# A change to a kernel

A Trainium2 kernel in raw Bass. Each change is traced through the code before it is run; then its result is given, and at the end why.

## The inputs

From the reference program:

~~~python
kernel_name = 'mk_vit_tower_postln_d2_tok_img768_r4_7edb49'
~~~

The reference program's inputs, by name, type and shape:

~~~text
x: float32 [64, 224, 224, 3]
L0_tok_W: float32 [192, 768]
L0_tok_b: float32 [192]
L0_tok_cls_token: float32 [1, 1, 192]
L0_tok_pos_embed: float32 [1, 197, 192]
L0_attn_W_qkv: float32 [192, 576]
L0_attn_b_qkv: float32 [576]
L0_attn_W_out: float32 [192, 192]
L0_attn_b_out: float32 [192]
L0_ffn_Wg: float32 [192, 4]
L0_ffn_bg: float32 [4]
L0_ffn_W1: float32 [4, 192, 768]
L0_ffn_b1: float32 [4, 768]
L0_ffn_W2: float32 [4, 768, 192]
L0_ffn_b2: float32 [4, 192]
L1_attn_sc_token: float32 [1, 196, 192]
L1_attn_W_qkv: float32 [192, 576]
L1_attn_W_proj: float32 [192, 192]
L1_attn_b_proj: float32 [192]
L1_ffn_w1: float32 [192, 768]
L1_ffn_b1: float32 [768]
L1_ffn_w2: float32 [768, 192]
L1_ffn_b2: float32 [192]
L1_ffn_router_w: float32 [192, 3]
L1_ffn_router_b: float32 [3]
L1_ffn_w_down: float32 [3, 192, 8]
L1_ffn_w_up: float32 [3, 8, 192]
~~~

## The kernel

This version passes the check below. Parts that the changes do not touch are left out, as marked.

~~~python
import concourse.bass as bass
from concourse import mybir
from contextlib import ExitStack
F32 = mybir.dt.float32
F16 = mybir.dt.float16
U32 = mybir.dt.uint32
I32 = mybir.dt.int32
ALU = mybir.AluOpType
ACT = mybir.ActivationFunctionType
AX = mybir.AxisListType
P = 128
E = 192
# ... lines 13 to 22 left out
CT = 3
CHUNK = CT * P
EPS = 1e-5
# ... lines 26 to 39 left out
        ins = nc.tensor.matmul(out, l, r, start=first and n == 0, stop=last and n == len(pairs) - 1)
# ... lines 41 to 51 left out
def setup(nc, loads_all, consts_d, masks, ident, ident16, sem, sb, sums, scratch, fill_d, tokens):
# ... lines 53 to 58 left out
    with nc.Block() as block:
# ... lines 60 to 89 left out
        def _(dve):
# ... lines 91 to 98 left out
            nc.vector.tensor_tensor(addend[:, :, :], pos[:, :, :], tokb[:, :, :], ALU.add)
# ... lines 100 to 121 left out
def attention(nc, layer, NB, src_d, dst_d, W, masks, ident, ident16, places, order, sem, sb, pb):
# ... lines 123 to 126 left out
    vcol, ocol = slice(2 * NG * P, 2 * NG * P + E), slice(2 * NG * P + E, 2 * NG * P + 2 * E)
    scale = float(E) ** -0.5 if L0 else float(HD) ** -0.5
    qtiles = token_tiles(NT)
    NKEYS = NT if L0 else NT + NSC
    NTE = NT + 1
    U = 3 if L0 else 6
    BG = U // NG
    SETS = 2 * BG
    GT = NG * NT
    n_ = lambda s: f"a{layer}_{s}"
    xtok = [sb(n_(f"xtok{i}"), [P, 2, 256 if not L0 else E], F32) for i in range(2)]
    xsp = sb(n_("xsp"), [P, 2, 2 * E], F16)
    xs = [sb(n_(f"xs{i}"), [P, 3, NTE], F16) for i in range(2)]
    xres = [sb(n_(f"xres{i}"), [P, 2, E], F32) for i in range(2)]
    patches = [sb(n_(f"patch{i}"), [P, KD, NT], F32) for i in range(2)] if L0 else None
    ones2 = sb(n_("ones2"), [P, P], F16) if L0 else None
    ph = sb(n_("ph"), [P, KD, NT], F16) if L0 else None
    pl = sb(n_("pl"), [P, KD, NT], F16) if L0 else None
    kq = [sb(n_(f"kq{i}"), [P, 4, GT], F16) for i in range(2)]
    vaug = [sb(n_(f"v{i}"), [P, 2, HEADS, 32], F32) for i in range(2)]
    nmax = sb(n_("nmax"), [P, 2, NG * P], F16)
    probs = [[sb(n_(f"p{i}{kt}"), [P, HG, NT], F32) for kt in range(2)] for i in range(SETS)]
    osb = [sb(n_(f"o{i}"), [P, NG, NT], F32) for i in range(2)]
    rsum = sb(n_("rsum"), [P, 2, HEADS], F32)
    otok = sb(n_("otok"), [P, 2, E], F32)
    osp = sb(n_("osp"), [P, 2, 2 * E], F16)
    os = sb(n_("os"), [P, 3, NTE], F16)
# ... lines 154 to 160 stand in the diff
    settle, tick = sb(n_("settle"), [1, 5], F32), sb(n_("tick"), [1, 1], F32)
    bk_lo = sb(n_("bk_lo"), [P, NG], F32) if L0 else None
    place = None if L0 else [sb(n_(f"place{i}"), [P, 2], U32) for i in range(2)]
    if not L0:
        sctok = sb(n_("sctok"), [P, 2, E], F32)
        kqs = sb(n_("kqs"), [P, 2, GT], F16)
        vs = sb(n_("vs"), [P, 2, HEADS, 32], F32)
    FB = 4
    S = pb(n_("S"), [P, HG, 512], F32)
    F = pb(n_("F"), [P, FB, 512], F32)
    K1, K2, Q1, Q2 = range(4)
    projected = [(which, g) for g in range(NG) for which in "KQ"] if L0 else [("K", 0), ("K", 1), ("Q", 0), ("Q", 1),
                                                                             ("K", 2), ("Q", 2)]
    KQW = 1 if L0 else 2
    def part(ks, which, rows, g, t0, m):
        at = which * GT + g * NT + t0
        return ks[rows, :, :].rearrange("p a c -> p (a c)")[:, at:at + m]
    def parse(word):
        name, ahead = word[:-2], int(word[-2:])
        digits = name.lstrip("abcdefghijklmnopqrstuvwxyzTQ")
        return name[:len(name) - len(digits)], int(digits or 0), ahead
    table = {eng: [parse(word) for word in text.split()] for eng, text in order.items()}
    turns = {}
    for items in table.values():
        for kind in {x[0] for x in items}:
            when = {idx: n - ahead * len(items) for n, (x, idx, ahead) in enumerate(items) if x == kind}
            assert max(when.values()) - min(when.values()) < len(items)
# ... lines 188 to 215 left out
            used, given = [u - len(PE_jobs) for u in used], {}
            for n, (kind, idx, _) in enumerate(PE_jobs):
                size = WIDE if kind == "max" else 1
                at = min(range(FB - size + 1), key=lambda b: max(used[b:b + size]))
                given[kind, idx] = list(range(at, at + size))
                used[at:at + size] = [n] * size
        return given
    banks = banks_of_all()
    bank = lambda kind, idx=0: F[:, banks[kind, idx][0], :]
    def bank_pair(idx, m, cols):
        b = banks["max", idx][0]
        return F[0:m, b:b + WIDE, 0:cols]
    def bank_users(kind, idx, img):
        n = [x[:2] for x in PE_jobs].index((kind, idx))
        ahead, found = PE_jobs[n][2], []
        for b in banks[kind, idx]:
            for d in range(1, 4 * len(PE_jobs)):
                turn, at = divmod(n - d, len(PE_jobs))
                other, oidx, oahead = PE_jobs[at]
                back = oahead - ahead + turn
                if b in banks[other, oidx] and (not isinstance(img, int) or 0 <= img + back < NB):
                    if (other, oidx, back) not in found:
                        found.append((other, oidx, back))
                    break
        return found
    done = {kind: sem(n_(kind + "_done")) for kind in sorted(turns) if kind not in ("gather", "norm", "store", "load")}
    assert turns["pv"] == turns["oc"] == list(range(NG)) and turns["sc"] == turns["ex"] == list(range(U))
# ... lines 243 to 249 stand in the diff
    if not L0:
        ctx_loaded, ctx_split = sem(n_("ctx_loaded")), sem(n_("ctx_split"))
        ctx_pe, ctx_act, ctx_dve = sem(n_("ctx_pe")), sem(n_("ctx_act")), sem(n_("ctx_dve"))
        ctx_keys = sem(n_("ctx_keys"))
    DL = 1 if L0 else 2
    def loads_until(img, k):
        half = img // 2 if isinstance(img, int) else (img - k) // 2
        return 16 * DL * (half + 1)
    def present(t, ahead):
        return not isinstance(t, int) or 0 <= t + ahead < NB
    def run(eng, name, body):
        def one(t, i):
            for kind, idx, ahead in table[name]:
                if present(t, ahead):
                    body(kind, idx, t + ahead, (i + ahead) % 2)
        for t in range(-2, min(4, NB + 1)):
            one(t, t % 2)
        pairs = max(0, (NB - 8) // 2)
        if pairs:
            with eng.Fori(0, pairs) as pair:
                one(pair * 2 + 4, 0)
                one(pair * 2 + 5, 1)
        for t in range(4 + 2 * pairs, NB + 1):
            one(t, t % 2)
    at = lambda img, size: bass.ds(img, size) if not isinstance(img, int) else slice(img, img + size)
    even = lambda m: m + m % 2
    def three(out, ntok):
# ... lines 277 to 281 left out
    with nc.Block() as block:
# ... lines 283 to 305 left out
        def _(pe):
            pe.wait_ge(const_ready, 1)
            def halves_T(out, src, tiles):
                b16 = out[:, 0:3 * NTE // 2].bitcast(F16)
                for third in range(3):
                    for tt, (t0, m) in enumerate(tiles):
                        m = even(m)
                        ins = nc.tensor.transpose(b16[:, third * NTE + t0:third * NTE + t0 + m],
                                                  src[0:m, tt, third * P:third * P + P], ident16[0:m, 0:m])
# ... lines 315 to 330 left out
            def values(out, xv, tiles, bias):
                for tt, (t0, m) in enumerate(tiles):
                    ins = tokens_by_weights(out[0:m, tt * E:tt * E + E], xv, slice(t0, t0 + m), vcol, tt == 0, not bias)
                    if bias:
                        ins = nc.tensor.matmul(out[0:m, tt * E:tt * E + E], ones2[:, 0:m], W["bv2"][:, 0, :],
# ... lines 336 to 379 left out
            def maxima(n, k):
                which, tt, pr = max_job(n)
# ... lines 382 to 390 left out
                t0, m = qtiles[tt]
# ... lines 392 to 408 left out
            def body(kind, idx, img, k):
# ... lines 410 to 441 left out
                elif kind == "neg":
                    pe.wait_ge(done["maxr"], last("maxr", img))
                    b16 = out[:, 0:3 * NTE // 2].bitcast(F16)
                    for g in range(NG):
                        for tt, (t0, m) in enumerate(qtiles):
                            m = even(m)
                            ins = nc.tensor.transpose(b16[:, g * NTE + t0:g * NTE + t0 + m], nmax[0:m, tt, P * g:P * g + P],
# ... lines 449 to 459 left out
                else:
                    pe.wait_ge(done["os"], nth("os", 0, img))
                    for tt, (t0, m) in enumerate(qtiles):
                        ins = tokens_by_weights(out[0:m, tt * E:tt * E + E], os, slice(t0, t0 + m), ocol, tt == 0, True)
# ... lines 464 to 466 left out
        def _(act):
            def values_out(vd, out, tiles):
                for tt, (t0, m) in enumerate(tiles):
                    src = out[0:m, tt * E:tt * E + E].rearrange("p (h d) -> p h d", h=HEADS)
                    ins = nc.scalar.activation(vd[0:m, tt, :, 0:HD], src, ACT.Copy)
# ... lines 472 to 535 left out
        def _(dve):
# ... lines 537 to 545 left out
            def body(kind, idx, img, k):
                if kind == "tokr":
# ... lines 548 to 550 left out
                    ins = nc.vector.tensor_tensor(xtok[k][0:m, idx, :], bank("tok", idx)[0:m, 0:E],
                                                  W["addend"][0:m, idx, :], ALU.add)
                elif kind == "low":
                    dve.wait_ge(done["high"], nth("high", idx, img))
                    out = bank("kq", idx)[:, 0:KQW * NT].rearrange("p (g t) -> p g t", t=NT)
                    if L0:
                        which, g = of_job(idx)[0]
                        to, high, bias = (K1, K2, NG + g) if which == "K" else (Q2, Q1, g)
                        ins = nc.vector.scalar_tensor_tensor(slot(kq[k], to, g, g + 1), out, W["bqk"][:, bias:bias + 1],
                                                             slot(kq[k], high, g, g + 1), ALU.add, ALU.subtract)
# ... lines 561 to 565 left out
                elif kind == "maxr":
# ... lines 567 to 569 left out
                    which, tt, pr = max_job(idx)
                    if which == "both":
                        m = qtiles[tt][1]
                        src = bank_pair(idx, m, 2 * NT).rearrange("p h (s t) -> p h s t", s=2)
                        dst = nmax[0:m, tt, 0:2 * P].rearrange("p (s a h c) -> p a h s c", s=2, a=2, h=2)[:, pr, :, :, HD]
# ... lines 575 to 577 left out
                    else:
                        m = qtiles[tt][1]
                        src = bank_pair(idx, m, NKEYS)
                        dst = nmax[0:m, tt, P * which + 32 * WIDE * pr:P * which + 32 * WIDE * (pr + 1)].rearrange(
                            "p (h c) -> p h c", c=32)[:, :, HD]
                    with nc.allow_low_precision("a shift of the exponent, the same for all keys"):
                        ins = nc.vector.tensor_reduce(out=dst, in_=src, op=ALU.max, axis=AX.X, negate=True)
                elif kind == "qm":
                    dve.wait_ge(done["neg"], nth("neg", 0, img))
                    dve.wait_ge(done["low"], last("low", img))
                    q2 = kq[k][:, Q2, :].rearrange("p (g t) -> p g t", g=NG)
                    ins = nc.vector.tensor_tensor(q2, q2, three(bank("neg"), NT), ALU.add)
                elif kind == "dv":
                    dve.wait_ge(done["div"], nth("div", idx, img))
                    t0, m = qtiles[idx]
                    o = bank("div", idx)[0:m, 0:NG * P].rearrange("p (h c) -> p h c", h=HEADS)
                    nc.vector.reciprocal(rsum[0:m, idx, :], o[:, :, HD]).then_inc(rec_ready, 1)
                    dve.wait_ge(rec_ready, nth("dv", idx, img))
                    if turns["dv"][0] == idx:
                        wait(dve, done["osplit"], nth("osplit", 0, img - 1))
                    ins = nc.vector.tensor_tensor(otok[0:m, idx, :].rearrange("p (h d) -> p h d", h=HEADS), o[:, :, 0:HD],
                                                  rsum[0:m, idx, :].unsqueeze(2).broadcast_to([m, HEADS, HD]), ALU.mult)
                elif kind == "rr":
                    dve.wait_ge(done["oproj"], nth("oproj", 0, img))
                    dve.wait_ge(done["xres"], nth("xres", 0, img))
                    wait(dve, h_ready, 2 * img)
                    for tt, (t0, m) in enumerate(qtiles):
                        ins = nc.vector.tensor_tensor(r[0:m, tt, :], bank("oproj")[0:m, tt * E:tt * E + E],
                                                      xres[k][0:m, tt, :], ALU.add)
                elif kind == "st":
                    dve.wait_ge(done["rr"], nth("rr", 0, img))
                    for tt, (t0, m) in enumerate(qtiles):
                        ins = nc.vector.bn_stats(st6[0:m, tt, :], r[0:m, tt, :])
                else:
# ... lines 612 to 620 stand in the diff
        def _(pool):
            pool.memset(settle[:, :], 0.0)
            pool.memset(nmax[:, :, :], 0.0)
            for v in vaug + ([] if L0 else [vs]):
                pool.memset(v[:, :, :, HD + 1:32], 0.0)
                pool.memset(v[:, :, :, HD:HD + 1], 1.0)
            if not L0:
                pool.memset(kqs[:, :, :], 0.0)
            pool.memset(otok[:, :, :], 0.0)
            pool.memset(mv[:, :, :], 1.0)
            pool.memset(mhalf[:, :], -0.5)
            for x in xtok:
                pool.memset(x[:, :, :], 0.0)
            if L0:
                pool.tensor_scalar(ones2[:, :], ident[:, :], 0.0, masks[:, C_ROW01:C_ROW01 + 1], ALU.mult, ALU.add)
            pool.memset(rstd[:, :], 0.0).then_inc(const_ready, 1)
            pool.wait_ge(const_ready, 1)
            AT_SPLIT, AT_NORM, AT_GATHER, AT_KEYS = range(1, 5)
            def settled(site):
                pool.tensor_tensor(settle[:, site:site + 1], settle[:, 0:1], settle[:, 0:1], ALU.add)
            def split(dst, src, high_ready, n):
                settled(AT_SPLIT)
                pool.tensor_copy(dst[:, :, 0:E], src[:, :, 0:E]).then_inc(high_ready, 1)
                pool.wait_ge(high_ready, n)
                return pool.tensor_tensor(dst[:, :, E:2 * E], src[:, :, 0:E], dst[:, :, 0:E], ALU.subtract)
            def shifted_keys(ks):
                return pool.tensor_scalar(ks[:, K2, :], ks[:, K1, :], masks[:, C_HI:C_HI + 1],
                                          masks[:, C_ONE:C_ONE + 1], ALU.mult, ALU.add)
            cx = 0 if L0 else 1
            if not L0:
                pool.wait_ge(ctx_loaded, 16)
                split(xsp, sctok, xhi_ready, 1).then_inc(ctx_split, 1)
                pool.wait_ge(ctx_dve, NG)
                shifted_keys(kqs).then_inc(ctx_keys, 1)
            def body(kind, idx, img, k):
                if kind == "gather":
                    wait(pool, done["xres"], nth("xres", 0, img - 2))
                    wait(pool, done["xsplit"], nth("xsplit", 0, img - 2))
                    if not isinstance(img, int) or img >= 2:
                        pool.wait_ge(loaded[k], loads_until(img - 2, k))
                    where = places[:, img, :] if isinstance(img, int) else \
                        places[:, bass.ds(img, 1), :].rearrange("p a k -> p (a k)")
# ... lines 663 to 665 left out
                    for tt, (t0, m) in enumerate(qtiles):
                        rows = bass.IndirectOffsetOnAxis(ap=place[k][0:m, tt:tt + 1], axis=0)
                        pool.indirect_dma_start(xtok[k][0:m, tt, :].bitcast(I32), None, src_d, rows).then_inc(loaded[k], 16)
                    return
                if kind == "plow":
                    pool.wait_ge(done["phigh"], nth("phigh", 0, img))
                    ins = pool.tensor_tensor(pl[:, :, :], patches[k][:, :, :], ph[:, :, :], ALU.subtract)
                elif kind == "keys":
                    pool.wait_ge(done["low"], last("low", img))
                    settled(AT_KEYS)
                    ins = shifted_keys(kq[k])
                elif kind == "xsplit":
                    if L0:
                        pool.wait_ge(done["tokr"], last("tokr", img))
                    else:
                        pool.wait_ge(loaded[k], loads_until(img, k))
                    if not isinstance(img, int) or img > 0:
                        pool.wait_ge(done["xT"], nth("xT", 0, img - 1))
                    elif not L0:
                        pool.wait_ge(ctx_pe, 1)
                    ins = split(xsp, xtok[k], xhi_ready, img + cx + 1)
                elif kind == "osplit":
                    pool.wait_ge(done["dv"], last("dv", img))
                    wait(pool, done["oT"], nth("oT", 0, img - 1))
                    ins = split(osp, otok, ohi_ready, img + 1)
                elif kind == "xres":
                    if L0:
                        pool.wait_ge(done["tokr"], last("tokr", img))
                    else:
                        pool.wait_ge(loaded[k], loads_until(img, k))
                    wait(pool, done["rr"], nth("rr", 0, img - 2))
                    ins = pool.tensor_tensor(xres[k][:, :, :], xtok[k][:, :, 0:E],
# ... lines 698 to 704 stand in the diff
                    else:
                        pool.wait_ge(stored[k], (img - k) * 16)
                    settled(AT_NORM)
                    for tt, (t0, m) in enumerate(qtiles):
                        ins = pool.tensor_scalar(hout[k][0:m, tt, :], r[0:m, tt, :], mv[0:m, tt, 0:1],
                                                 rstd[0:m, tt:tt + 1], ALU.subtract, ALU.mult)
                        ins.then_inc(h_ready, 1)
                    return
                ins.then_inc(done[kind], 1)
            run(pool, "POOL", body)
def ffn(nc, NC, src_d, dst_d, W, ident16, sem, sb, pb):
    SL = KD
    LAG = 2
    GC = 32
    NR = 3
    LR = 32
    n_ = lambda s: f"f1_{s}"
    w1h, w1l, w2h, w2l = W["w1h"], W["w1l"], W["w2h"], W["w2l"]
    xtok = [sb(n_(f"xtok{i}"), [P, CT, E], F32) for i in range(2)]
    xsp = sb(n_("xsp"), [P, CT, 2 * E], F16)
    xs = [sb(n_(f"xs{i}"), [P, 3, CHUNK], F16) for i in range(2)]
    hid = [sb(n_(f"hid{i}"), [P, CHUNK], F32) for i in range(2)]
    hh = [sb(n_(f"hh{i}"), [P, CHUNK], F16) for i in range(3)]
    hl = [sb(n_(f"hl{i}"), [P, CHUNK], F16) for i in range(3)]
    acc = sb(n_("acc"), [P, CT, E], F32)
    xres = [sb(n_(f"xres{i}"), [P, CT, E], F32) for i in range(2)]
# ... lines 731 to 737 stand in the diff
    top = sb(n_("top"), [P, CT], F32)
    below = sb(n_("below"), [P, CT, NR], F32)
    base_e = sb(n_("base_e"), [P, CT, NR], F32)
    ex = sb(n_("ex"), [P, CT, NR], F32)
    least = sb(n_("least"), [P, CT], F32)
    eq = sb(n_("eq"), [P, CT, NR + 1], F32)
    dropped = sb(n_("dropped"), [P, CT, NR], F32)
    kept = sb(n_("kept"), [P, CT, NR], F32)
    share = sb(n_("share"), [P, CT, NR], F32)
    den = sb(n_("den"), [P, CT], F32)
    comb = sb(n_("comb"), [P, CT, NR], F32)
    low = sb(n_("low"), [P, CT, NR * 8], F32)
    settle = sb(n_("settle"), [1, 2], F32)
    lowf = sb(n_("lowf"), [P, CT, NR * 8], F32)
    lowc = sb(n_("lowc"), [P, CT, 3 * LR], F16)
    lowT = [sb(n_(f"lowT{i}"), [3 * LR, CHUNK], F16) for i in range(2)]
    U = [pb(n_(f"U{i}"), [P, CHUNK], F32) for i in range(2)]
    Y = pb(n_("Y"), [P, CT, 512], F32)
    X = [pb(n_(f"X{i}"), [P, 512], F32) for i in range(2)]
    G = pb(n_("G"), [P, 512], F32)
    loaded = [sem(n_(f"loaded{i}")) for i in range(2)]
    xhi_ready = sem(n_("xhi_ready"))
    xsp_ready = sem(n_("xsp_ready"))
    xT_done = sem(n_("xT_done"))
    xs_ready = sem(n_("xs_ready"))
    gate_done = sem(n_("gate_done"))
    gate_step = sem(n_("gate_step"))
    ex_ready = sem(n_("ex_ready"))
    low_ready = sem(n_("low_ready"))
    lowT_done = sem(n_("lowT_done"))
    lowT_ready = sem(n_("lowT_ready"))
    up_done = sem(n_("up_done"))
    gelu_done = sem(n_("gelu_done"))
    hh_ready = sem(n_("hh_ready"))
    hl_ready = sem(n_("hl_ready"))
    down_done = sem(n_("down_done"))
    y_done = sem(n_("y_done"))
    y_read = sem(n_("y_read"))
    st_ready = sem(n_("st_ready"))
    rstd_ready = sem(n_("rstd_ready"))
    h_ready = sem(n_("h_ready"))
    stored = [sem(n_(f"stored{i}")) for i in range(2)]
# ... lines 780 to 786 stand in the diff
    lowT_bank = G[:, 0:CHUNK // 2].bitcast(F16)
    def loads_until(t, i):
        half = t // 2 if isinstance(t, int) else (t - i) // 2
        return 16 * (half + 1)
    def tok_view(d, t):
        s = slice(t * CHUNK, t * CHUNK + CHUNK) if isinstance(t, int) else bass.ds(t * CHUNK, CHUNK)
        return d[s, :].rearrange("(c p) f -> p c f", c=CT)
    def run(eng, body):
        def shifted(t, i, front, core, tail):
            if not isinstance(t, int) or t >= 0:
                body(t, i, front, core, tail)
        run_steps(eng, NC, shifted)
    def carried(t, n, core, tail):
        if n >= LAG:
            return (t, n - LAG) if core else None
        return (t - 1, SL - LAG + n) if tail else None
    with nc.Block() as block:
        @block.sync
        def _(sp):
            def load(t, i):
                sp.dma_start(xtok[i][:, :, :], tok_view(src_d, t)).then_inc(loaded[i], 16)
            def body(t, i, front, core, tail):
                j = 1 - i
                if front:
                    wait(sp, xres_ready, t)
                    load(t + 1, j)
                if tail:
                    sp.wait_ge(h_ready, CT * t)
# ... lines 815 to 926 left out
        def _(dve):
            wide = lambda a: a.unsqueeze(2).broadcast_to([P, CT, NR])
            def router_choice(t):
                dve.wait_ge(low_ready, t + 1)
                nc.vector.tensor_tensor(lg[:, :, :], G[:, 0:CT * GC].rearrange("p (c k) -> p c k", c=CT)[:, :, 0:NR],
                                        W["bg"][:, 0:NR].unsqueeze(1).broadcast_to([P, CT, NR]),
                                        ALU.add).then_inc(gate_step, 1)
# ... lines 934 to 946 left out
            def router_shares(t):
# ... lines 948 to 952 left out
                nc.vector.scalar_tensor_tensor(share[:, :, :], ex[:, :, :], 1e-6, kept[:, :, :], ALU.mult,
                                               ALU.add).then_inc(gate_step, 1)
                dve.wait_ge(gate_step, GS * t + 9)
                nc.vector.tensor_reduce(out=den[:, :], in_=share[:, :, :], op=ALU.add, axis=AX.X).then_inc(gate_step, 1)
# ... lines 957 to 974 left out
            def body(t, i, front, core, tail):
                j = 1 - i
                for n in range(SL):
                    if tail and n == LAG - 1:
                        combine(t - 1, j)
                    if core:
                        dve.wait_ge(hh_ready, t * SL + n + 1)
                        nc.vector.tensor_tensor(hl[n % 3][:, :], hid[n % 2][:, :], hh[n % 3][:, :],
                                                ALU.subtract).then_inc(hl_ready, 1)
                    if core and n == 0:
                        router_choice(t)
                    if tail and n == LAG:
                        stats(t - 1)
                    if core and n == 3:
                        router_shares(t)
                    if core and n == 4:
                        combined_low(t)
                    if tail and n == 5:
                        dve.wait_ge(rstd_ready, t)
                        wait_stored(t, j)
                        for c in range(CT):
                            nc.vector.tensor_scalar(hout[j][:, c, :], acc[:, c, :], mv[:, c, 0:1], rstd[:, c:c + 1],
                                                    ALU.subtract, ALU.mult).then_inc(h_ready, 1)
            def combine(t, i):
                wait(dve, h_ready, CT * t)
                dve.wait_ge(xres_ready, t + 1)
                dve.wait_ge(y_done, t + 1)
                nc.vector.tensor_tensor(acc[:, :, :], Y[:, :, 0:E], xres[i][:, :, :], ALU.add).then_inc(y_read, 1)
            def stats(t):
                dve.wait_ge(y_read, t + 1)
# ... lines 1005 to 1015 stand in the diff
                else:
                    dve.wait_ge(stored[j], (t - 1 - j) * 8)
            dve.wait_ge(const_ready, 1)
            run(dve, body)
        @block.gpsimd
        def _(pool):
            pool.memset(settle[:, :], 0.0)
            pool.memset(mhalf[:, :], -0.5)
            pool.memset(base_e[:, :, :], 2.718281828459045)
            for k in range(3):
                pool.memset(lowc[:, :, LR * k:LR * k + 8], 0.0)
            pool.memset(eq[:, :, 0:1], 1.0)
            pool.memset(eq[:, :, NR:NR + 1], 0.0)
            pool.memset(rstd[:, :], 0.0).then_inc(const_ready, 1)
            def split(t, i):
                pool.wait_ge(loaded[i], loads_until(t, i))
                wait(pool, xT_done, 2 * t)
                pool.tensor_tensor(settle[:, 1:2], settle[:, 0:1], settle[:, 0:1], ALU.add)
                pool.tensor_copy(xsp[:, :, 0:E], xtok[i][:, :, :]).then_inc(xhi_ready, 1)
                pool.wait_ge(xhi_ready, t + 1)
                pool.tensor_tensor(xsp[:, :, E:2 * E], xtok[i][:, :, :], xsp[:, :, 0:E], ALU.subtract).then_inc(xsp_ready, 1)
            def residual(t, i):
                wait(pool, y_read, t - 1)
                pool.tensor_tensor(xres[i][:, :, :], xtok[i][:, :, :],
                                   W["b2"][:, 0:1, :].broadcast_to([P, CT, E]), ALU.add).then_inc(xres_ready, 1)
            pool.wait_ge(const_ready, 1)
            split(0, 0)
            residual(0, 0)
            def body(t, i, front, core, tail):
                j = 1 - i
                if front:
                    split(t + 1, j)
                if core:
                    pool.wait_ge(gate_step, GS * t + 4)
# ... lines 1050 to 1056 stand in the diff
def route(nc, NC, src_d, sorted_d, place_d, W, weights, ident, rc_d, tri_d, ones_d, table, places, sem, sb, pb):
    n_ = lambda s: f"rt_{s}"
    RING = 6
    WRING, WCOLS = 4, 768
    pieces = []
    for src, hi, lo, size, _ in weights:
        for c in range(0, size, WCOLS):
            m, most = min(WCOLS, size - c), lo.shape[1]
            pieces.append((src[:, c:c + m], hi[:, c:c + m], lo[:, c:min(c + m, most)] if c < most else None, m))
    assert len(pieces) < NC
    raw = [sb(n_(f"raw{i}"), [P, WCOLS], F32) for i in range(WRING)]
    with_lo = lambda p: sum(x[2] is not None for x in pieces[:max(0, p)])
    rc = sb(n_("rc"), [P, NEXP + 2 * SLOTS_X], F32)
    tri, ones = sb(n_("tri"), [P, P], F16), sb(n_("ones"), [P, P], F16)
    xtok = [sb(n_(f"xtok{i}"), [P, CT, 256], F32) for i in range(RING)]
    xT = [sb(n_(f"xT{i}"), [P, 2, CHUNK], F32) for i in range(2)]
    lg = sb(n_("lg"), [P, CT, NEXP], F32)
    top = sb(n_("top"), [P, CT], F32)
    seen = sb(n_("seen"), [P, CT, NEXP + 1], F32)
    chosen = [sb(n_(f"chosen{i}"), [P, CT, NEXP], F16) for i in range(2)]
    base = sb(n_("base"), [P, NEXP], F32)
    at = sb(n_("at"), [P, CT, NEXP], F32)
    place = sb(n_("place"), [P, NC * CT], U32)
    place_f, place_t = sb(n_("place_f"), [P, P], F32), sb(n_("place_t"), [P, P], U32)
    count = sb(n_("count"), [P, NEXP], F32)
    over = sb(n_("over"), [P, NEXP, SLOTS_X], F32)
    need = sb(n_("need"), [P, NEXP], F32)
    cum = sb(n_("cum"), [P, NEXP - 1], F32)
# ... lines 1085 to 1114 left out
    with nc.Block() as block:
# ... lines 1116 to 1194 left out
        def _(dve):
# ... lines 1196 to 1203 left out
            then(nc.vector.tensor_scalar(base[:, :], rc[:, C_REG], 0.0, None, ALU.add))
            for t in steps:
                n = t + 1
                if 0 <= n < NC:
# ... lines 1208 to 1210 left out
                    nc.vector.tensor_tensor(lg[:, :, :], G[i][:, :].rearrange("p (c k) -> p c k", c=CT), bias,
                                            ALU.add).then_inc(gate_read, 1)
# ... lines 1213 to 1221 left out
                if t >= 0:
# ... lines 1223 to 1225 left out
                    then(nc.vector.tensor_tensor(at[:, :, :], R[i][:, 0:CT * NEXP].rearrange("p (c e) -> p c e", c=CT),
                                                 base[:, :].unsqueeze(1).broadcast_to([P, CT, NEXP]), ALU.add))
                    then(nc.vector.tensor_tensor(at[:, :, :], at[:, :, :], chosen[i][:, :, :], ALU.mult))
                    nc.vector.tensor_tensor(base[:, :], base[:, :], R[i][:, CT * NEXP:CT * NEXP + NEXP],
                                            ALU.add).then_inc(rank_read, 1)
                    with nc.allow_low_precision("whole numbers below 2 ** 24"):
                        nc.vector.tensor_reduce(out=place[:, CT * t:CT * t + CT], in_=at[:, :, :], op=ALU.add,
# ... lines 1233 to 1243 left out
            then(nc.vector.tensor_scalar(table[:, 2, 0:NEXP], base[:, :], 0.0, None, ALU.add))
            then(nc.vector.tensor_tensor(count[:, :], base[:, :], rc[:, C_REG], ALU.subtract))
            then(nc.vector.tensor_tensor(over[:, :, :], more(count[:, :], NEXP), steps_c, ALU.is_gt))
            then(nc.vector.tensor_reduce(out=need[:, :], in_=over[:, :, :], op=ALU.add, axis=AX.X))
            then(nc.vector.tensor_tensor(cum[:, 0:1], need[:, 0:1], need[:, 0:1], ALU.max))
            for e in range(1, NEXP - 1):
                then(nc.vector.tensor_tensor(cum[:, e:e + 1], cum[:, e - 1:e], need[:, e:e + 1], ALU.add))
            then(nc.vector.tensor_tensor(past[:, :, :], slots_c, more(cum[:, :], NEXP - 1), ALU.is_ge))
            then(nc.vector.tensor_tensor(first[:, :, :], past[:, :, :], more(need[:, 0:NEXP - 1], NEXP - 1), ALU.mult))
            then(nc.vector.tensor_reduce(out=expert[:, :], in_=past[:, :, :].rearrange("p e s -> p s e"), op=ALU.add,
                                         axis=AX.X))
            then(nc.vector.tensor_reduce(out=start[:, :], in_=first[:, :, :].rearrange("p e s -> p s e"), op=ALU.add,
                                         axis=AX.X))
            then(nc.vector.tensor_scalar(table[:, 0, :], expert[:, :], 0.0, None, ALU.add))
            then(nc.vector.tensor_tensor(start[:, :], rc[:, C_SLOT], start[:, :], ALU.subtract))
            then(nc.vector.tensor_scalar(start[:, :], start[:, :], float(CHUNK), None, ALU.mult))
            nc.vector.scalar_tensor_tensor(table[:, 1, :], expert[:, :], float(REGION), start[:, :], ALU.mult,
                                           ALU.add).then_inc(table_ready, 1)
# ... lines 1262 to 1265 left out
        def _(pool):
            pool.memset(zero[:, :], 0.0)
            pool.memset(places[:, :, :], 0)
            pool.memset(place_f[:, :], 0.0)
            pool.memset(seen[:, :, 0:1], 0.0).then_inc(const_ready, 1)
            for t in range(NC):
                i = t % RING
                pool.wait_ge(place_ready, t + 1)
                for c in range(CT):
                    at_c = place[:, CT * t + c:CT * t + c + 1]
                    pool.indirect_dma_start(sorted_d, bass.IndirectOffsetOnAxis(ap=at_c, axis=0),
                                            xtok[i][:, c, :].bitcast(I32), None).then_inc(scattered[i], 16)
            for i in range(RING):
                pool.wait_ge(scattered[i], 16 * CT * len(range(i, NC, RING)))
def expert_ffn(nc, NC, NB, src_d, dst_d, place_d, places, W, table, ident, sem, sb, pb):
    LAG = 2
    FRONT = 3
    SL = KD
    n_ = lambda s: f"x_{s}"
    w1h, w1l, w2h, w2l = W["w1h"], W["w1l"], W["w2h"], W["w2l"]
    xtok = [sb(n_(f"xtok{i}"), [P, CT, 256], F32) for i in range(2)]
    xh = [sb(n_(f"xh{i}"), [P, 2, CHUNK], F16) for i in range(2)]
    xl = [sb(n_(f"xl{i}"), [P, CHUNK], F16) for i in range(2)]
    hid = [sb(n_(f"hid{i}"), [P, CHUNK], F32) for i in range(2)]
    hh = [sb(n_(f"hh{i}"), [P, CHUNK], F16) for i in range(3)]
    hl = [sb(n_(f"hl{i}"), [P, CHUNK], F16) for i in range(3)]
    acc = sb(n_("acc"), [P, CT, E], F32)
    xres = [sb(n_(f"xres{i}"), [P, CT, E], F32) for i in range(2)]
# ... lines 1294 to 1300 stand in the diff
    Y = [pb(n_(f"Y{i}"), [P, E], F32) for i in range(CT)]
    X = [pb(n_(f"X{i}"), [P, CHUNK], F32) for i in range(2)]
    loaded = [sem(n_(f"loaded{i}")) for i in range(2)]
    stored = [sem(n_(f"stored{i}")) for i in range(2)]
    placed = sem(n_("placed"))
    xT_done = sem(n_("xT_done"))
    xh_ready = sem(n_("xh_ready"))
    xl_ready = sem(n_("xl_ready"))
    up_done = sem(n_("up_done"))
    gelu_done = sem(n_("gelu_done"))
    hh_ready = sem(n_("hh_ready"))
    hl_ready = sem(n_("hl_ready"))
    down_done = sem(n_("down_done"))
    y_done = sem(n_("y_done"))
    y_read = sem(n_("y_read"))
    xres_ready = sem(n_("xres_ready"))
    st_ready = sem(n_("st_ready"))
# ... lines 1318 to 1324 stand in the diff
    def slot(eng, row, t, most):
        at = table[0:1, row, t:t + 1] if isinstance(t, int) else table[0:1, row, bass.ds(t, 1)]
        return eng.value_load(at, min_val=0, max_val=most)
    def expert_of(eng, t):
        return slot(eng, 0, t, NEXP - 1)
    def rows_of(eng, d, t):
        return d[bass.ds(slot(eng, 1, t, NEXP * REGION - CHUNK), CHUNK), :].rearrange("(c p) f -> p c f", c=CT)
    def run(eng, body):
        run_steps(eng, NC, body)
    with nc.Block() as block:
        @block.sync
        def _(sp):
            def body(t, i, front, core, tail):
                j = 1 - i
                if front:
                    here = rows_of(sp, src_d, t + 1)
                    wait(sp, xres_ready, t)
                    sp.dma_start(xtok[j][:, :, :].bitcast(I32), here).then_inc(loaded[j], 16)
                if tail:
                    there = rows_of(sp, dst_d, t - 1)
                    sp.wait_ge(h_ready, CT * t)
                    sp.dma_start(there[:, :, 0:E], hout[j][:, :, :].bitcast(I32)).then_inc(stored[j], 16)
                    sp.dma_start(there[:, :, E:256], hout[j][:, :, EA:E].bitcast(I32)).then_inc(stored[j], 16)
            run(sp, body)
            for i in range(2):
                sp.wait_ge(stored[i], 32 * ((NC + 1 - i) // 2))
        @block.tensor
        def _(pe):
# ... lines 1353 to 1406 left out
        def _(act):
            for tt, (t0, m) in enumerate(token_tiles(NT)):
                there = place_d[0:NB * NT, :].rearrange("(b n) o -> n b o", n=NT)[t0:t0 + m, :, :]
                act.dma_start(places[0:m, :, tt:tt + 1], there, allow_slow_non_contiguous=True).then_inc(placed, 16)
# ... lines 1411 to 1443 left out
        def _(dve):
# ... lines 1445 to 1450 left out
            def body(t, i, front, core, tail):
                j = 1 - i
                for n in range(SL if core else LAG + 3):
                    if tail and n == LAG - 1:
                        combine(t - 1, j)
                    if core:
                        dve.wait_ge(hh_ready, t * SL + n + 1)
                        nc.vector.tensor_tensor(hl[n % 3][:, :], hid[n % 2][:, :], hh[n % 3][:, :],
                                                ALU.subtract).then_inc(hl_ready, 1)
                    if n == FRONT and front:
                        split(t + 1, j)
                    if tail and n == LAG:
                        stats(t - 1)
                    if tail and n == LAG + 2:
                        dve.wait_ge(rstd_ready, t)
                        wait_stored(t, j)
                        for c in range(CT):
                            nc.vector.tensor_scalar(hout[j][:, c, :], acc[:, c, :], mv[:, c, 0:1], rstd[:, c:c + 1],
                                                    ALU.subtract, ALU.mult).then_inc(h_ready, 1)
            def combine(t, i):
                wait(dve, h_ready, CT * t)
                dve.wait_ge(xres_ready, t + 1)
                for c in range(CT):
                    dve.wait_ge(y_done, CT * t + c + 1)
                    nc.vector.tensor_tensor(acc[:, c, :], Y[c][:, :], xres[i][:, c, :], ALU.add).then_inc(y_read, 1)
            def stats(t):
                for c in range(CT):
# ... lines 1478 to 1488 stand in the diff
                else:
                    dve.wait_ge(stored[j], (t - 1 - j) * 16)
            dve.wait_ge(const_ready, 1)
            split(0, 0)
            def shifted(t, i, front, core, tail):
                if not isinstance(t, int) or t >= 0:
                    body(t, i, front, core, tail)
            run(dve, shifted)
        @block.gpsimd
        def _(pool):
            pool.memset(mhalf[:, :], -0.5)
            pool.memset(rstd[:, :], 0.0).then_inc(const_ready, 1)
            def body(t, i, front, core, tail):
                if core:
                    pool.wait_ge(loaded[i], loads_until(t, i))
                    wait(pool, y_read, CT * (t - 1))
                    e = expert_of(pool, t)
                    pool.wait_ge(xT_done, 2 * t + 2)
                    pool.tensor_tensor(xres[i][:, :, :], xtok[i][:, :, 0:E],
                                       W["b2"][:, bass.ds(e, 1), :].broadcast_to([P, CT, E]),
# ... lines 1509 to 1515 stand in the diff
            run(pool, shifted)
def vit_tower(nc, NB, a, out):
    NC = -(-NB * NT // CHUNK)
    TOK = NC * CHUNK
    scratch = [nc.dram_tensor(f"h{n}", (TOK, E), F32, kind="Internal").ap() for n in (0, 2)]
    grouped = [nc.dram_tensor(f"grouped{n}", (NEXP * REGION, 256), I32, kind="Internal").ap() for n in range(2)]
    place_d = nc.dram_tensor("place_d", (TOK, 1), U32, kind="Internal").ap()
    flat = lambda t: t[:, :].rearrange("p a -> p a") if len(t.shape) == 2 else t[:, :, :].rearrange("p a b -> p (a b)")
    with ExitStack() as whole:
        keep = lambda name, shape, dt: whole.enter_context(nc.sbuf_tensor("sb_" + name, shape, dt))
        masks, ident, ident16 = keep("masks", [P, C_N], F32), keep("ident", [P, P], F32), keep("ident16", [P, P], F16)
        table, places = keep("table", [P, 3, SLOTS_X], I32), keep("places", [P, NB, 2], U32)
        loads, later = [], []
        def halves(name, src, shape, late=False, lo_tiles=None):
            hi = keep(name + "_hi", shape, F16)
            lo = keep(name + "_lo", [P, lo_tiles or shape[1], shape[2]], F16)
            size = 1
            for s in shape[1:]:
                size *= s
            (later if late else loads).append((flat(src), flat(hi), flat(lo), size, P))
            return hi, lo
        def single(name, src, shape):
            t = keep(name, shape, F32)
            size = 1
            for s in shape[1:]:
                size *= s
            loads.append((flat(src), flat(t), None, size, shape[0]))
# ... lines 1543 to 1686 left out
~~~

## The check

Each version is built for the chip and then run in the instruction-level simulator with its race detector on. The run must end, and the outputs must be finite and agree with the reference within bounds. A version can fail by a data race, a semaphore race, a deadlock, NaN or inf, wrong values, a read of memory that it has not written, or a refusal by the build. The simulator fills memory that was never written with NaN and refuses most reads of bytes that still belong to an earlier tile.

## Change 1, to the kernel above

~~~diff
--- before.py
+++ after.py
@@ -154,7 +154,6 @@
     r = sb(n_("r"), [P, 2, E], F32)
     st6 = sb(n_("st6"), [P, 2, 6], F32)
     mv = sb(n_("mv"), [P, 2, 2], F32)
-    ve = sb(n_("ve"), [P, 2], F32)
     rstd = sb(n_("rstd"), [P, 2], F32)
     mhalf = sb(n_("mhalf"), [P, 2], F32)
     hout = [sb(n_(f"h{i}"), [P, 2, E], F32) for i in range(2)]
@@ -243,7 +242,7 @@
     loaded = [sem(n_(f"loaded{i}")) for i in range(2)]
     stored = [sem(n_(f"stored{i}")) for i in range(2)]
     xhi_ready, ohi_ready = sem(n_("xhi_ready")), sem(n_("ohi_ready"))
-    rec_ready, st_ready, rstd_ready = sem(n_("rec_ready")), sem(n_("st_ready")), sem(n_("rstd_ready"))
+    rec_ready, rstd_ready = sem(n_("rec_ready")), sem(n_("rstd_ready"))
     h_ready = sem(n_("h_ready"))
     const_ready, bias_ready = sem(n_("const_ready")), sem(n_("bias_ready"))
     place_ready = sem(n_("place_ready"))
@@ -612,9 +611,7 @@
                     dve.wait_ge(done["st"], nth("st", 0, img))
                     nc.vector.memset(tick[:, :], 0.0)
                     for tt, (t0, m) in enumerate(qtiles):
-                        nc.vector.bn_aggr(mv[0:m, tt, :], st6[0:m, tt, :]).then_inc(st_ready, 1)
-                    dve.wait_ge(st_ready, 2 * (img + 1))
-                    ins = nc.vector.tensor_scalar(ve[:, :], mv[:, :, 1], EPS, None, ALU.add)
+                        ins = nc.vector.bn_aggr(mv[0:m, tt, :], st6[0:m, tt, :])
                 ins.then_inc(done[kind], 1)
             run(dve, "DVE", body)
         @block.gpsimd
@@ -698,7 +695,7 @@
                                              W["bo"][:, :].unsqueeze(1).broadcast_to([P, 2, E]), ALU.add)
                 else:
                     pool.wait_ge(done["spread"], nth("spread", 0, img))
-                    pool.tensor_tensor(rstd[:, :], ve[:, :], mhalf[:, :], ALU.pow).then_inc(rstd_ready, 1)
+                    pool.scalar_tensor_tensor(rstd[:, :], mv[:, :, 1], EPS, mhalf[:, :], ALU.add, ALU.pow).then_inc(rstd_ready, 1)
                     pool.wait_ge(rstd_ready, img + 1)
                     if isinstance(img, int):
                         wait(pool, stored[k], 32 * ((img - k) // 2))
@@ -731,7 +728,6 @@
     hout = [sb(n_(f"h{i}"), [P, CT, E], F32) for i in range(2)]
     st6 = sb(n_("st6"), [P, CT, 6], F32)
     mv = sb(n_("mv"), [P, CT, 2], F32)
-    ve = sb(n_("ve"), [P, CT], F32)
     rstd = sb(n_("rstd"), [P, CT], F32)
     mhalf = sb(n_("mhalf"), [P, CT], F32)
     lg = sb(n_("lg"), [P, CT, NR], F32)
@@ -780,7 +776,7 @@
     const_ready = sem(n_("const_ready"))
     xres_ready = sem(n_("xres_ready"))
     GS = 15
-    NS = 2 * CT + 1
+    NS = 2 * CT
     FRONT = 3
     LOWT = 5
     halves_of = lambda bank, a: bank[:, 0:CHUNK].bitcast(F16).rearrange("p (a t) -> p a t", a=2)[:, a, :]
@@ -1005,11 +1001,8 @@
                 for c in range(CT):
                     nc.vector.bn_stats(st6[:, c, :], acc[:, c, :]).then_inc(st_ready, 1)
                 dve.wait_ge(st_ready, NS * t + CT)
-                nc.vector.memset(ve[:, :], 0.0)
                 for c in range(CT):
                     nc.vector.bn_aggr(mv[:, c, :], st6[:, c, :]).then_inc(st_ready, 1)
-                dve.wait_ge(st_ready, NS * t + 2 * CT)
-                nc.vector.tensor_scalar(ve[:, :], mv[:, :, 1], EPS, None, ALU.add).then_inc(st_ready, 1)
             def wait_stored(t, j):
                 if isinstance(t, int):
                     wait(dve, stored[j], 16 * ((t - 1 - j) // 2))
@@ -1050,7 +1043,7 @@
                     pool.tensor_tensor(ex[:, :, :], base_e[:, :, :], below[:, :, :], ALU.pow).then_inc(ex_ready, 1)
                 if tail:
                     pool.wait_ge(st_ready, NS * t)
-                    pool.tensor_tensor(rstd[:, :], ve[:, :], mhalf[:, :], ALU.pow).then_inc(rstd_ready, 1)
+                    pool.scalar_tensor_tensor(rstd[:, :], mv[:, :, 1], EPS, mhalf[:, :], ALU.add, ALU.pow).then_inc(rstd_ready, 1)
                 if front:
                     residual(t + 1, j)
             run(pool, body)
@@ -1294,7 +1287,6 @@
     hout = [sb(n_(f"h{i}"), [P, CT, E], F32) for i in range(2)]
     st6 = sb(n_("st6"), [P, CT, 6], F32)
     mv = sb(n_("mv"), [P, CT, 2], F32)
-    ve = sb(n_("ve"), [P, CT], F32)
     rstd = sb(n_("rstd"), [P, CT], F32)
     mhalf = sb(n_("mhalf"), [P, CT], F32)
     U = [pb(n_(f"U{i}"), [P, CHUNK], F32) for i in range(2)]
@@ -1318,7 +1310,7 @@
     rstd_ready = sem(n_("rstd_ready"))
     h_ready = sem(n_("h_ready"))
     const_ready = sem(n_("const_ready"))
-    NS = 2 * CT + 1
+    NS = 2 * CT
     def loads_until(t, i):
         half = t // 2 if isinstance(t, int) else (t - i) // 2
         return 16 * (half + 1)
@@ -1478,11 +1470,8 @@
                     dve.wait_ge(y_read, CT * t + c + 1)
                     nc.vector.bn_stats(st6[:, c, :], acc[:, c, :]).then_inc(st_ready, 1)
                 dve.wait_ge(st_ready, NS * t + CT)
-                nc.vector.memset(ve[:, :], 0.0)
                 for c in range(CT):
                     nc.vector.bn_aggr(mv[:, c, :], st6[:, c, :]).then_inc(st_ready, 1)
-                dve.wait_ge(st_ready, NS * t + 2 * CT)
-                nc.vector.tensor_scalar(ve[:, :], mv[:, :, 1], EPS, None, ALU.add).then_inc(st_ready, 1)
             def wait_stored(t, j):
                 if isinstance(t, int):
                     wait(dve, stored[j], 32 * ((t - 1 - j) // 2))
@@ -1509,7 +1498,7 @@
                                        ALU.add).then_inc(xres_ready, 1)
                 if tail:
                     pool.wait_ge(st_ready, NS * t)
-                    pool.tensor_tensor(rstd[:, :], ve[:, :], mhalf[:, :], ALU.pow).then_inc(rstd_ready, 1)
+                    pool.scalar_tensor_tensor(rstd[:, :], mv[:, :, 1], EPS, mhalf[:, :], ALU.add, ALU.pow).then_inc(rstd_ready, 1)
             def shifted(t, i, front, core, tail):
                 if not isinstance(t, int) or t >= 0:
                     body(t, i, front, core, tail)
~~~

### Trace

1. The hunks in order.
- Attention: `ve` [P,2] is removed.
- Attention: semaphore `st_ready` is removed; `rec_ready` and `rstd_ready` stay.
- Attention DVE "spread": the two `bn_aggr` lose their increments. The wait `2 * (img + 1)` and the add into `ve` go. The last `bn_aggr` becomes `ins`, which increments `done["spread"]`.
- Attention Pool "norm": the pow becomes `scalar_tensor_tensor` over `mv[:, :, 1]`, EPS and `mhalf`.
- ffn: `ve` is removed and `NS` goes from 7 to 6. In `stats` the memset of `ve`, the wait at `NS * t + 2 * CT` and the add go. The Pool pow changes as above.
- expert_ffn: the same set of edits.

2. Attention, who orders the first `bn_aggr` before the Pool read? For image 0, DVE waits on `done["st"]`, issues the `tick` memset, then `bn_aggr` for tt=0 and tt=1, and only tt=1 increments `done["spread"]`. Pool waits `done["spread"], nth("spread", 0, img)` and then reads both columns of `mv[:, :, 1]`. The increment sits on an engine instruction and fires when that instruction completes. The Trainium skill's PSUM page calls the VectorE queue strict FIFO, and its VectorE page says the next op does not start until the pipe has emptied. Tile 0's aggregate is therefore finished before tile 1's completes. Its warning about same-engine read-after-write concerns a reader following a writer with no semaphore. Here the reader is on Pool and has a semaphore, and the two `bn_aggr` write different columns and read different `st6` columns.

3. Rows that `bn_aggr` does not write. `bn_aggr` writes `mv[0:m, tt, :]`, while Pool now reads all 128 partitions. `pool.memset(mv[:, :, :], 1.0)` fills the rest, before the last memset's `const_ready` and before `pool.wait_ge(const_ready, 1)`. The memset and the read have the same partition-to-core split. Unused rows give (1 + 1e-5)^-0.5, which is finite. `mhalf` is also filled whole. DVE's wait on `const_ready` before its first `mv` write is in lines left out, but the old add read the same `mv` bytes on DVE and that opening is not altered.

4. Can DVE overwrite `mv` while the Pool pow still reads it? For image 1, "rr" has `wait(dve, h_ready, 2 * img)`, a wait for 2. Those two increments come from the norm instructions of image 0. Before them Pool passes `pool.wait_ge(rstd_ready, img + 1)`, which is 1, so the pow has completed. "st" waits for `done["rr"]` and "spread" for `done["st"]`, so the next `bn_aggr` is behind the pow. For a middle image, say 5, the values are h_ready 10 and rstd_ready 5, and the chain is the same. The last image has no later writer. The old norm already read `mv[0:m, tt, 0:1]`, but the new read is covered by its own completion wait, not by that resemblance.

5. The ffn counts, CT = 3 and NS = 6. `stats(0)`: three `bn_stats` bring st_ready to 3, the wait is 6*0 + 3 = 3, and three `bn_aggr` bring it to 6. Pool with tail at t=1 waits NS*1 = 6, which is met exactly when all three aggregates are done. `stats(1)`: `bn_stats` to 9, wait 6 + 3 = 9, aggregates to 12, and Pool at t=2 waits 12. At a middle t = 10 Pool waits 60, the last value of `stats(9)`. The final tail at t = NC waits 6*NC, the total after `stats(NC-1)`. There is no shortfall and so no hang.

6. Could increments of another step satisfy those waits early? Between `stats(t-1)` and `stats(t)` DVE executes `dve.wait_ge(rstd_ready, t)` at n == 5. Pool raises rstd_ready to t only after seeing NS*t. So no `bn_stats` of the next step starts until Pool has read the count. The same wait protects `st6` from being overwritten under the earlier `bn_aggr`, and `mv` from being overwritten under the pow. A mixed count is closed off.

7. The removed wait in `stats` at `NS * t + 2 * CT` protected the DVE read of `mv` by the add. DVE's other reader is the `tensor_scalar` into `hout`, using `mv[:, c, 0:1]`. It stands after `rstd_ready` t, which implies that Pool saw all 6*t increments. That pointer scalar is ordered by a semaphore, as the skill's same-engine warning requires.

8. What did the memset of `ve` do? It stood between the wait at `NS * t + CT` and the first `bn_aggr`, writing bytes that the add later overwrote. It looks like a spacer. `bn_aggr` reads `st6` after a wait for all three `bn_stats`, so the semaphore itself orders the read, and the VectorE page names a semaphore as one sufficient cure. Attention keeps `tick`; the difference is in spacing, not in an ordering edge.

9. `rstd` reuse in ffn: Pool's next pow waits on st_ready 6*(t+1), raised by DVE instructions that follow the `hout` operations of step t in the FIFO. They also follow in completion. In expert_ffn the `hout` operations come at n == LAG + 2, after `stats` at n == LAG. `combine` for the next step adds `wait(dve, h_ready, CT * t)`, so all readers of `rstd` have completed before the next `bn_stats`.

10. expert_ffn counts: each `bn_stats` first waits `y_read, CT * t + c + 1`. st_ready reaches 3, then 6, and Pool at tail t=1 waits 6. For t=2 it is 9, then 12, and the wait is 12. The last tail waits 6*NC. `dve.wait_ge(rstd_ready, t)` again separates the steps. Pool's core part waits `y_read, CT * (t - 1)` before its tail, which `combine(t-2)` supplies, so no new cycle forms.

11. Is the new operation well formed? The argument order matches the DVE uses in this file: out, in0, scalar, in1, op0, op1, with a float immediate as in `ex[:, :, :], 1e-6, kept[:, :, :], ALU.mult`. It computes (var + EPS) pow -0.5, the former formula in fp32. The shapes are [P,2] or [P,CT] on all tensors. `mv[:, :, 1]` is fp32 with a step of 8 bytes, in SBUF, so Pool may read it and the byte step does not exceed the 8-byte fetch. No PSUM operand appears.

12. Does Pool accept `scalar_tensor_tensor` with pow as the second op? Printed lines use it only on DVE; Pool uses `tensor_tensor` with pow, and `tensor_scalar` with two ops. The Trainium skill does not say whether this form exists on GpSimd. This remains open; it is the main route to a refusal.

13. Leftover names: no printed line mentions `ve` any more, nor attention's `st_ready`. Space only shrinks.

14. Weighing. Counts, write-after-read and read-after-write all close. The riskiest new access is Pool's read of `mv[:, :, 1]`, closed in attention by `pool.wait_ge(done["spread"], ...)` and against overwriting by `wait(dve, h_ready, 2 * img)`; in the two ffn bodies it is closed by `pool.wait_ge(st_ready, NS * t)` and `dve.wait_ge(rstd_ready, t)`. The only fault left standing as possible is a build refusal of the fused Pool instruction. The forecast is that the version will pass.

Verdict before the run: it passes the check (chance of passing: 66 in 100).

### Result

The version was refused by the build.

~~~text
ValueError: I-4172: Engine Pool is invalid for TensorScalarPtr instruction. Must be DVE. A scalar_tensor_tensor runs only on the Vector engine (DVE), and the compiler refuses the program. Use nc.vector.scalar_tensor_tensor
  line 711, in _: run(pool, "POOL", body)
  line 265, in run: one(t, t % 2)
  line 263, in one: body(kind, idx, t + ahead, (i + ahead) % 2)
  line 698, in body: pool.scalar_tensor_tensor(rstd[:, :], mv[:, :, 1], EPS, mhalf[:, :], ALU.add, ALU.pow).then_inc(rstd_ready, 1)
~~~

## Trying a fix

Step 12 left this open. I-4172 refuses Pool's `scalar_tensor_tensor` at line 698, reached through lines 711, 265 and 263. The same form stands in `ffn` and `expert_ffn`. Pool already runs two-operation `tensor_scalar`, which needs no second tensor, since every element of `mhalf` is -0.5.

~~~diff
--- before.py
+++ after.py
@@ -696,5 +696,5 @@
                 else:
                     pool.wait_ge(done["spread"], nth("spread", 0, img))
-                    pool.scalar_tensor_tensor(rstd[:, :], mv[:, :, 1], EPS, mhalf[:, :], ALU.add, ALU.pow).then_inc(rstd_ready, 1)
+                    pool.tensor_scalar(rstd[:, :], mv[:, :, 1], EPS, mhalf[:, 0:1], ALU.add, ALU.pow).then_inc(rstd_ready, 1)
                     pool.wait_ge(rstd_ready, img + 1)
                     if isinstance(img, int):
@@ -1044,5 +1044,5 @@
                 if tail:
                     pool.wait_ge(st_ready, NS * t)
-                    pool.scalar_tensor_tensor(rstd[:, :], mv[:, :, 1], EPS, mhalf[:, :], ALU.add, ALU.pow).then_inc(rstd_ready, 1)
+                    pool.tensor_scalar(rstd[:, :], mv[:, :, 1], EPS, mhalf[:, 0:1], ALU.add, ALU.pow).then_inc(rstd_ready, 1)
                 if front:
                     residual(t + 1, j)
@@ -1499,5 +1499,5 @@
                 if tail:
                     pool.wait_ge(st_ready, NS * t)
-                    pool.scalar_tensor_tensor(rstd[:, :], mv[:, :, 1], EPS, mhalf[:, :], ALU.add, ALU.pow).then_inc(rstd_ready, 1)
+                    pool.tensor_scalar(rstd[:, :], mv[:, :, 1], EPS, mhalf[:, 0:1], ALU.add, ALU.pow).then_inc(rstd_ready, 1)
             def shifted(t, i, front, core, tail):
                 if not isinstance(t, int) or t >= 0:
~~~

The build should accept Pool's `tensor_scalar`: `ones2` already takes an immediate and then a pointer scalar. It computes (var + EPS) to the power -0.5 with one write of `rstd`, so counts, waits and space are unchanged. New is `pow` as a `tensor_scalar` operation on Pool, printed only under `tensor_tensor`. A second fault hidden by the refusal, such as an ordering edge lost with `ve`, is the smaller risk. Chance of passing: 82 in 100.

The patched version was refused by the build.

~~~text
AssertionError: tensor_scalar on nc.gpsimd: op0=add and op1=pow must each be one of bypass, add, subtract, mult, max, min, is_equal, is_gt, is_ge, is_le, is_lt, the Pool engine's TENSOR_SCALAR op set (neuron-cc: NCC_IXCG966 "Instruction engine check failed (Pool)"; a bit-vector op pair is a Vector-engine-only form there, NCC_IBIR766). not_equal and the bit-vector ops run on nc.vector.tensor_scalar; divide, pow, mod and abs_max on neither engine's tensor_scalar
  line 711, in _: run(pool, "POOL", body)
  line 265, in run: one(t, t % 2)
  line 263, in one: body(kind, idx, t + ahead, (i + ahead) % 2)
  line 698, in body: pool.tensor_scalar(rstd[:, :], mv[:, :, 1], EPS, mhalf[:, 0:1], ALU.add, ALU.pow).then_inc(rstd_ready, 1)
~~~

### A second try, on top of the first

The first fault is gone, but the first patch fell short at the same statement. Pool's `tensor_scalar` is accepted, yet its op set leaves out `pow`; line 698 passes op0=add and op1=pow. Pool's `tensor_scalar` can do the add, and `tensor_tensor` with `mhalf` did the power in the passing kernel. This repair uses both instructions, with the add completed before the power. `rstd` can hold var + EPS, so `ve` stays removed and DVE keeps the shorter work. In attention the add brings `rstd_ready` to 2 * img + 1 and the power to 2 * img + 2. In both ffn bodies three `bn_stats`, three `bn_aggr` and Pool's add make seven increments of `st_ready`: Pool waits NS * t - 1, adds, then waits NS * t. DVE's waits on `rstd_ready` keep one increment per step.

~~~diff
--- before.py
+++ after.py
@@ -696,6 +696,8 @@
                 else:
                     pool.wait_ge(done["spread"], nth("spread", 0, img))
-                    pool.tensor_scalar(rstd[:, :], mv[:, :, 1], EPS, mhalf[:, 0:1], ALU.add, ALU.pow).then_inc(rstd_ready, 1)
-                    pool.wait_ge(rstd_ready, img + 1)
+                    pool.tensor_scalar(rstd[:, :], mv[:, :, 1], EPS, None, ALU.add).then_inc(rstd_ready, 1)
+                    pool.wait_ge(rstd_ready, 2 * img + 1)
+                    pool.tensor_tensor(rstd[:, :], rstd[:, :], mhalf[:, :], ALU.pow).then_inc(rstd_ready, 1)
+                    pool.wait_ge(rstd_ready, 2 * img + 2)
                     if isinstance(img, int):
                         wait(pool, stored[k], 32 * ((img - k) // 2))
@@ -777,5 +779,5 @@
     xres_ready = sem(n_("xres_ready"))
     GS = 15
-    NS = 2 * CT
+    NS = 2 * CT + 1
     FRONT = 3
     LOWT = 5
@@ -1043,6 +1045,8 @@
                     pool.tensor_tensor(ex[:, :, :], base_e[:, :, :], below[:, :, :], ALU.pow).then_inc(ex_ready, 1)
                 if tail:
+                    pool.wait_ge(st_ready, NS * t - 1)
+                    pool.tensor_scalar(rstd[:, :], mv[:, :, 1], EPS, None, ALU.add).then_inc(st_ready, 1)
                     pool.wait_ge(st_ready, NS * t)
-                    pool.tensor_scalar(rstd[:, :], mv[:, :, 1], EPS, mhalf[:, 0:1], ALU.add, ALU.pow).then_inc(rstd_ready, 1)
+                    pool.tensor_tensor(rstd[:, :], rstd[:, :], mhalf[:, :], ALU.pow).then_inc(rstd_ready, 1)
                 if front:
                     residual(t + 1, j)
@@ -1311,5 +1315,5 @@
     h_ready = sem(n_("h_ready"))
     const_ready = sem(n_("const_ready"))
-    NS = 2 * CT
+    NS = 2 * CT + 1
     def loads_until(t, i):
         half = t // 2 if isinstance(t, int) else (t - i) // 2
@@ -1498,6 +1502,8 @@
                                        ALU.add).then_inc(xres_ready, 1)
                 if tail:
+                    pool.wait_ge(st_ready, NS * t - 1)
+                    pool.tensor_scalar(rstd[:, :], mv[:, :, 1], EPS, None, ALU.add).then_inc(st_ready, 1)
                     pool.wait_ge(st_ready, NS * t)
-                    pool.tensor_scalar(rstd[:, :], mv[:, :, 1], EPS, mhalf[:, 0:1], ALU.add, ALU.pow).then_inc(rstd_ready, 1)
+                    pool.tensor_tensor(rstd[:, :], rstd[:, :], mhalf[:, :], ALU.pow).then_inc(rstd_ready, 1)
             def shifted(t, i, front, core, tail):
                 if not isinstance(t, int) or t >= 0:
~~~

Add stands in the printed op set, and Pool's `tensor_tensor` with `pow` passed before. At t=1 Pool waits 6, raises `st_ready` to 7 and waits 7; DVE's next wait is 7 + 3 = 10, reached after `rstd_ready`. The new risks are the in-place power, the omitted second operation on Pool, and a count or ordering edge that lines left out depend on. These weigh little against the matching arithmetic. Chance of passing: 86 in 100.

The patched version passed the check.

The run confirms the split in all three bodies under the check; the patched version was not run on a chip. It does not test each hunk alone. The patch cures the fault for the check: no Pool instruction has a refused form now. It gives up the fusion into one Pool instruction and the lower `NS = 2 * CT`, and adds a Pool wait in each body. `ve` and DVE's add stay removed.

## Why change 1 failed

Both rules come from the build's messages: `scalar_tensor_tensor` runs only on DVE, and `pow` belongs to neither engine's `tensor_scalar`, so a fused add and power has no form on Pool in either instruction. Before the change DVE did the add into `ve` and Pool took the power in a `tensor_tensor`, so each instruction was one that its engine accepts.

On a chip. The build refuses this version, so no program exists and nothing reaches a chip.

The trace in hindsight. Step 12 reached the right place, "Does Pool accept `scalar_tensor_tensor` with pow as the second op?", but left it open, and step 14 still forecast a pass. Step 11 had called the operation well formed from argument order, shapes and memory, using DVE calls such as the one on `share` as its model. Those settle the signature, not the engine. The printed code gave a warning: every other `scalar_tensor_tensor` is on `nc.vector`, while Pool's printed powers are all `tensor_tensor`. That pattern is evidence, not proof, and deserved more weight against both the forecast of step 14 and that of the first try, which put `pow` into a `tensor_scalar`.

Step 2 also overstates its support. It cites the pipe emptying to say that tile 0's `bn_aggr` is finished, but the VectorE page calls the DRAIN "not a data-visibility fence" and says that a next op that is not held starts earlier. The patched version keeps that single increment after the second `bn_aggr`, and passed, so the checker accepts it. It also leaves out the memset of `ve` in both ffn bodies, so step 8's view that no spacer is needed there holds for the check.

To carry over. When a change moves an operation to another engine or fuses it with another there, check that the engine accepts that instruction and each operation in it, apart from operand shapes and memories. `scalar_tensor_tensor` is for the Vector engine only, `pow` that Pool takes in a `tensor_tensor` is refused in the `tensor_scalar` of either engine, and an open doubt about such a form on a new call should weigh heavily in the forecast.
